# A change to a kernel

A Trainium2 kernel in raw Bass. Each change is traced through the code before it is run; then its result is given, and at the end why.

## The inputs

From the reference program:

~~~python
kernel_name = 'mk_rec_standalone_d1_rec_r8_23d28b'
_drawn_inputs = setup_inputs
def setup_inputs(seed: int=0):
    np.random.seed(seed)
    _w = jnp.asarray
    def _rec_inputs():
        import jax
        import jax.numpy as jnp
        _rk = jax.random.key(seed)
        r_inputs = -0.000611745 + 1.00059 * jax.random.normal(jax.random.fold_in(_rk, 1), (2048, 39, 16), jnp.float32)
        return r_inputs
    r_inputs = _rec_inputs()
    def _L0_rec_setup():
        import jax, jax.numpy as jnp
        import numpy as np
        B, M, K = (512, 39, 16)
        CIN_LAYERS = [128, 128, 128]
        key = jax.random.key(seed)
        ks = jax.random.split(key, 8)
        inputs = jax.random.normal(ks[0], (B, M, K), jnp.float32)
        params = {}
        h = M
        for i, f in enumerate(CIN_LAYERS):
            params[f'W{i}'] = jax.random.normal(ks[1 + 2 * i], (h * M, f), jnp.float32) * 0.05
            params[f'b{i}'] = jnp.zeros((f,), jnp.float32)
            h = f // 2
        out_size = sum((f // 2 for f in CIN_LAYERS))
        params['W_lin'] = jax.random.normal(ks[7], (out_size, 1), jnp.float32) * 0.05
        return {'inputs': inputs, **params}
    _L0_rec_all = _L0_rec_setup()
    _L0_rec_in = {k: v for k, v in _L0_rec_all.items() if k in ('W0', 'b0', 'W1', 'b1', 'W2', 'b2', 'W_lin')}
    del _L0_rec_all
    return {'r_inputs': r_inputs, 'L0_rec_W0': _L0_rec_in['W0'], 'L0_rec_b0': _L0_rec_in['b0'], 'L0_rec_W1': _L0_rec_in['W1'], 'L0_rec_b1': _L0_rec_in['b1'], 'L0_rec_W2': _L0_rec_in['W2'], 'L0_rec_b2': _L0_rec_in['b2'], 'L0_rec_W_lin': _L0_rec_in['W_lin']}
def setup_inputs(seed=0):
    import zlib
    import numpy as np
    out = dict(_drawn_inputs(seed))
    spreads = {'L0_rec_b0': (0.0, 0.1), 'L0_rec_b1': (0.0, 0.1), 'L0_rec_b2': (0.0, 0.458)}
    factors = {}
    for name, (base, spread) in spreads.items():
        noise = np.random.default_rng([zlib.crc32(name.encode()), seed]).standard_normal(out[name].shape)
        drawn = base * np.exp(spread * noise) if base else spread * noise
        out[name] = jnp.asarray(drawn.astype(out[name].dtype))
    for name, factor in factors.items():
        out[name] = (out[name] * factor).astype(out[name].dtype)
    return out
~~~

## The kernel

This version passes the check below.

~~~python
from contextlib import ExitStack
import concourse.bass as bass
from concourse import mybir
F32 = mybir.dt.float32
ALU = mybir.AluOpType
ACT = mybir.ActivationFunctionType
P = 128
QUAD = 32
BANK = 512
def cin_kernel(nc, x, w0, w0_mirror, w1, w2, b0, b1, b2, w_lin, out, dims):
    BATCH, M, K, F = dims
    HALF = F // 2
    NBLK = x.shape[0]
    NB = x.shape[2]
    BB = NB // K
    D = (M + 1) // 2
    DPC = P // M
    C0 = (D - 2) // DPC
    IC = M - QUAD
    ROWS0 = [DPC * M + (IC if c < 2 else 0) for c in range(C0)]
    QPT = P // QUAD
    T = M // QPT
    T2, T1 = T, T + 1
    CHUNKS = [(0, t) for t in range(T)] + [(0, T2)] + [(1, t) for t in range(T)] + [(0, T1)]
    CH = len(CHUNKS)
    ORDER = [CH - 1] + list(range(CH - 1))
    RUNS = [(0, 1), (1, 1), (2, 2), (4, 2), (6, 2), (8, 2), (10, 1), (11, 1), (12, 2), (14, 2), (16, 2), (18, 2)]
    RUN_OF = [n for n, (_, w) in enumerate(RUNS) for _ in range(w)]
    NR = len(RUNS)
    X0_GROUPS = [(0, 1), (1, 2), (2, 4), (4, C0)]
    XB_GROUPS = [(0, 1), (1, 3), (3, 5), (5, T)]
    NH = NB // BANK
    RING = 10
    U = 2
    assert NH == 2 and 2 * CH % RING == 0 and NBLK % U == 0 and HALF == 2 * QUAD and M == QPT * T + 3
    assert D == DPC * C0 + 2 and DPC * M + IC <= P
    STEPS = NBLK // U
    ROT_LOADS = [DPC + 1, DPC + 1, DPC, DPC]
    BC_T1, BC_T2 = len(XB_GROUPS), len(XB_GROUPS) + 1
    BC_LOADS = [QPT] * len(XB_GROUPS) + [1, 2]
    SMALL = 7
    TAIL_RUNS, TAIL = 8, 12
    LAST = NBLK - 1
    assert BATCH == P // QUAD * BANK
    with ExitStack() as ctx:
        def sb(name, shape):
            return ctx.enter_context(nc.sbuf_tensor(name, shape, F32))
        def ps(name, shape):
            return ctx.enter_context(nc.psum_tensor(name, shape, F32))
        def sem(name):
            return ctx.enter_context(nc.semaphore(name))
        w0_sb = sb("w0_sb", [P, C0 + 1, F])
        w1_sb = sb("w1_sb", [P, CH, F])
        w2_sb = sb("w2_sb", [P, CH, HALF])
        bias = sb("bias", [P, 3])
        wl_col = sb("wl_col", [P, 2])
        ones = sb("ones", [P, QUAD])
        x_rep = sb("x_rep", [P, NB])
        x_rot = sb("x_rot", [P, C0, NB])
        x_seed = sb("x_seed", [P, NB])
        x_rep_s = sb("x_rep_s", [P, BANK])
        x_rot_s = sb("x_rot_s", [P, BANK])
        x_bc = sb("x_bc", [P, U, T + 2, NB])
        prev = [[sb(f"prev{l}{a}", [P, NB]) for a in range(2)] for l in (1, 2)]
        prod = sb("prod", [P, RING, NB])
        w0m_sb = prod[:, RING - 1, 0:(C0 + 1) * F].rearrange("p (c f) -> p c f", f=F)
        res01 = [sb("res01", [P, NB]), x_seed]
        res2 = sb("res2", [P, BANK])
        sum01 = sb("sum01", [P, BB])
        sum2 = sb("sum2", [P, BB])
        pool01 = sb("pool01", [P, BATCH])
        pool2 = sb("pool2", [P, BB + BATCH])
        y_sb = x_seed[:, 0:BANK]
        acc0 = ps("acc0", [P, NH, BANK])
        acc1 = ps("acc1", [P, NH, BANK])
        acc2 = ps("acc2", [P, BANK])
        acc_y = ps("acc_y", [P, BANK])
        w0_loaded = sem("w0_loaded")
        w0_cleared = sem("w0_cleared")
        w0_ready = sem("w0_ready")
        w1_loaded = sem("w1_loaded")
        w2_loaded = sem("w2_loaded")
        w2_ready = sem("w2_ready")
        small_loaded = sem("small_loaded")
        ones_ready = sem("ones_ready")
        split_loaded = sem("split_loaded")
        pairs_asked = sem("pairs_asked")
        rep_loaded = sem("rep_loaded")
        seed_cleared = sem("seed_cleared")
        seed_loaded = sem("seed_loaded")
        seed_spread = sem("seed_spread")
        rot_loaded = [sem(f"rot_loaded{g}") for g in range(len(X0_GROUPS))]
        bc_loaded = [[sem(f"bc_loaded{u}{g}") for g in range(len(XB_GROUPS) + 2)]
                     for u in range(U)]
        prod0_ready = sem("prod0_ready")
        prod_ready = sem("prod_ready")
        chunk_used = sem("chunk_used")
        split_used = sem("split_used")
        acc0_full = sem("acc0_full")
        prev_ready = [sem(f"prev{l}_ready") for l in (1, 2)]
        res01_ready = sem("res01_ready")
        res2_ready = sem("res2_ready")
        res2_cleared = sem("res2_cleared")
        sum01_ready = sem("sum01_ready")
        sum2_ready = sem("sum2_ready")
        pooled = sem("pooled")
        y_ready = sem("y_ready")
        y_copied = sem("y_copied")
        y_stored = sem("y_stored")
        block = ctx.enter_context(nc.Block())
        @block.sync
        def _(sp):
            def rows_of(i, first, ap, col=0):
                base = x[i, first:first + 1, col:NB]
                return bass.AP(tensor=base.tensor, offset=base.offset, ap=ap)
            def load_split(i):
                for h in range(NH):
                    rows = slice(HALF * h, HALF * h + HALF)
                    src = rows_of(i, IC, [[NB, QUAD], [0, 2], [1, BANK]], BANK * h)
                    sp.dma_start(x_rep_s[rows, :], src).then_inc(split_loaded, 16)
                    src = rows_of(i, IC + D - 2, [[NB, QUAD], [NB, 2], [1, BANK]], BANK * h)
                    sp.dma_start(x_rot_s[rows, :], src).then_inc(split_loaded, 16)
            def load_pairs(i):
                for r, n in ((0, 48), (48, 48), (96, ROWS0[0] - 96)):
                    sp.dma_start(x_rep[r:r + n, :], x[i, r % M:r % M + n, :]).then_inc(rep_loaded, 16)
                for g, (c0, c1) in enumerate(X0_GROUPS):
                    for d in range(DPC):
                        src = rows_of(i, DPC * c0 + d, [[NB, M], [DPC * NB, c1 - c0], [1, NB]])
                        sp.dma_start(x_rot[M * d:M * d + M, c0:c1, :], src).then_inc(rot_loaded[g], 16)
                    if g < 2:
                        src = x[i, D - 2 + g:D - 2 + g + IC, :]
                        sp.dma_start(x_rot[DPC * M:DPC * M + IC, g, :], src).then_inc(rot_loaded[g], 16)
            def load_bc(i, u):
                for g, (t0, t1) in enumerate(XB_GROUPS):
                    for q in range(QPT):
                        src = rows_of(i, QPT * t0 + q, [[0, QUAD], [QPT * NB, t1 - t0], [1, NB]])
                        sp.dma_start(x_bc[QUAD * q:QUAD * q + QUAD, u, t0:t1, :], src).then_inc(bc_loaded[u][g], 16)
                for q in range(2):
                    src = rows_of(i, QPT * T + q, [[0, HALF], [1, NB]])
                    sp.dma_start(x_bc[HALF * q:HALF * q + HALF, u, T2, :], src).then_inc(bc_loaded[u][BC_T2], 16)
                src = rows_of(i, M - 1, [[0, P], [1, NB]])
                sp.dma_start(x_bc[:, u, T1, :], src).then_inc(bc_loaded[u][BC_T1], 16)
            load_split(0)
            load_pairs(0)
            sp.dma_start(w1_sb[:], w1).then_inc(w1_loaded, 16)
            sp.dma_start(w2_sb[:], w2).then_inc(w2_loaded, 16)
            sp.wait_ge(split_used, 1)
            load_split(1)
            sp.wait_ge(acc0_full, 1)
            load_pairs(1)
            load_bc(1, 1)
            sp.wait_ge(split_used, 2)
            load_split(2)
            sp.wait_ge(acc0_full, 2)
            load_pairs(2)
            sp.wait_ge(prod_ready, 2 * NR)
            load_bc(2, 0)
            sp.wait_ge(split_used, 3)
            load_split(3)
            sp.wait_ge(acc0_full, 3)
            load_pairs(3)
            sp.wait_ge(prod_ready, 4 * NR)
            load_bc(3, 1)
            with sp.Fori(1, STEPS - 1) as j:
                for u in range(U):
                    i = j * U + u
                    sp.wait_ge(split_used, i + 2)
                    load_split(i + 2)
                    sp.wait_ge(acc0_full, i + 2)
                    sp.sem_inc(pairs_asked, 1)
                    load_pairs(i + 2)
                    sp.wait_ge(prod_ready, i * (2 * NR) + 2 * NR)
                    load_bc(i + 2, u)
            sp.wait_ge(y_copied, 1)
            y_rows = x_seed[0:P - QUAD + 1:QUAD, 0:BANK]
            sp.dma_start(out, y_rows).then_inc(y_stored, 16)
            sp.wait_ge(y_stored, 16)
        @block.vector
        def _(dve):
            def seed(t):
                rows = ((0, HALF, T), (HALF, P, T + 1)) if t == T2 else ((0, P, T + 2 if t == T1 else t),)
                for r0, r1, row in rows:
                    nc.vector.stream_shuffle(x_bc[r0:r1, 0, t, :], x_seed[r0:r1, :],
                                             [row] * QUAD).then_inc(seed_spread, 1)
            def product_split(i):
                dve.wait_ge(split_loaded, i * (32 * NH) + 32 * NH)
                nc.vector.tensor_tensor(x_rot_s[:], x_rot_s[:], x_rep_s[:], ALU.mult).then_inc(prod0_ready, 1)
            def products0(i, seeds=()):
                dve.wait_ge(rep_loaded, i * (16 * 3) + 16 * 3)
                for g, (c0, c1) in enumerate(X0_GROUPS):
                    dve.wait_ge(rot_loaded[g], i * (16 * ROT_LOADS[g]) + 16 * ROT_LOADS[g])
                    for c in range(c0, c1):
                        r = x_rot[0:ROWS0[c], c, :]
                        nc.vector.tensor_tensor(r, r, x_rep[0:ROWS0[c], :], ALU.mult).then_inc(prod0_ready, 1)
                        if c < len(seeds):
                            seed(seeds[c])
            def product(layer, n, u, phase=0):
                pos, w = RUNS[n]
                a, t = CHUNKS[ORDER[pos]]
                s = (phase + pos) % RING
                old, new = prev[layer - 1][a], x_bc[:, u, t, :]
                if w == 2:
                    twice = old[:].rearrange("p (o n) -> p o n", o=1).to_broadcast([P, w, NB])
                    mul = nc.vector.tensor_tensor(prod[:, s:s + w, :], twice, x_bc[:, u, t:t + w, :], ALU.mult)
                elif layer == 1 and t == T1:
                    for h in range(NH):
                        k, cols = slice(HALF * h, HALF * h + HALF), slice(BANK * h, BANK * h + BANK)
                        mul = nc.vector.tensor_tensor(prod[k, s, cols], old[k, cols], new[k, cols], ALU.mult)
                else:
                    mul = nc.vector.tensor_tensor(prod[:, s, :], old[:], new, ALU.mult)
                mul.then_inc(prod_ready, 1)
            def products1_seeded():
                spread = {0: 1, 1: 2, 2: 4, 3: 6, 4: 8, 5: 10, 6: 12}
                late = {2: (6,), 3: (7, 8), 4: (T2,)}
                for n, (pos, w) in enumerate(RUNS):
                    if n in spread:
                        dve.wait_ge(seed_spread, spread[n])
                    if pos in (0, 11):
                        dve.wait_ge(prev_ready[0], 1 if pos == 0 else 2)
                    dve.wait_ge(chunk_used, pos + w)
                    product(1, n, 0)
                    for t in late.get(n, ()):
                        seed(t)
            def products1(i, u, loads, first, phase=0):
                group = {t0: g for g, (t0, _) in enumerate(XB_GROUPS)}
                group[T1], group[T2] = BC_T1, BC_T2
                for n, (pos, w) in enumerate(RUNS):
                    a, t = CHUNKS[ORDER[pos]]
                    if a == 0 and t in group:
                        dve.wait_ge(bc_loaded[u][group[t]], loads * (16 * BC_LOADS[group[t]]))
                    if pos in (0, 11):
                        dve.wait_ge(prev_ready[0], i * 2 + (1 if pos == 0 else 2))
                    dve.wait_ge(chunk_used, first + pos + w)
                    product(1, n, u, phase)
            def products2(i, u, first, part=range(NR)):
                for n in part:
                    pos, w = RUNS[n]
                    if pos in (0, 11):
                        dve.wait_ge(prev_ready[1], i * 2 + (1 if pos == 0 else 2))
                    dve.wait_ge(chunk_used, first + pos + w)
                    product(2, n, u)
            def channel_sum(total, res):
                return nc.vector.tensor_reduce(total[:], res[:].rearrange("p (k b) -> p b k", b=BB),
                                               mybir.AxisListType.X, ALU.add)
            def channel_sum01(i, a):
                dve.wait_ge(res01_ready, i * 2 + 3)
                channel_sum(sum01, res01[a]).then_inc(sum01_ready, 1)
            def channel_sum2(i):
                dve.wait_ge(res2_ready, i + 1)
                channel_sum(sum2, res2).then_inc(sum2_ready, 1)
            nc.vector.memset(ones[:], 1.0).then_inc(ones_ready, 1)
            nc.vector.memset(res2[:], 0.0).then_inc(res2_cleared, 1)
            dve.sem_inc(sum01_ready, 2)
            dve.wait_ge(w0_loaded, 32)
            nc.vector.memset(w0m_sb[0:M, 0, :], 0.0).then_inc(w0_cleared, 1)
            dve.wait_ge(w0_cleared, 1)
            nc.vector.tensor_tensor(w0_sb[:], w0_sb[:], w0m_sb, ALU.add).then_inc(w0_ready, 1)
            product_split(0)
            dve.wait_ge(seed_loaded, 16 * 2 * QPT)
            products0(0, [T1, 0, 1, 2, 3])
            seed(4)
            seed(5)
            products1_seeded()
            channel_sum2(0)
            product_split(1)
            products0(1)
            products2(0, 0, CH)
            product_split(2)
            products1(1, 1, 1, 2 * CH)
            channel_sum2(1)
            products0(2)
            channel_sum01(0, 0)
            products2(1, 1, 3 * CH)
            with dve.Fori(1, STEPS - 1) as j:
                for u in range(U):
                    i = j * U + u
                    product_split(i + 1)
                    products1(i, u, j + u, i * (2 * CH))
                    channel_sum2(i)
                    products0(i + 1)
                    channel_sum01(i - 1, 1 - u)
                    products2(i, u, i * (2 * CH) + CH)
            n = (LAST - 1) * (2 * CH)
            product_split(LAST)
            products1(LAST - 1, 0, STEPS - 1, n)
            channel_sum2(LAST - 1)
            products0(LAST)
            channel_sum01(LAST - 2, 1)
            products2(LAST - 1, 0, n + CH, range(TAIL_RUNS))
            products1(LAST, 1, STEPS, n + CH + TAIL, TAIL)
            products2(LAST - 1, 0, n + 2 * CH, range(TAIL_RUNS, NR))
            channel_sum01(LAST - 1, 0)
            products2(LAST, 1, n + 3 * CH)
            channel_sum2(LAST)
            channel_sum01(LAST, 1)
            channel_sum2(NBLK)
            dve.wait_ge(y_ready, 1)
            nc.vector.tensor_copy(y_sb, acc_y[:]).then_inc(y_copied, 1)
        @block.gpsimd
        def _(pool):
            nc.gpsimd.memset(x_seed[:], 0.0).then_inc(seed_cleared, 1)
            pool.wait_ge(seed_cleared, 1)
            pool.wait_ge(w2_loaded, 16)
            nc.gpsimd.memset(w2_sb[HALF:P, CH - 1, :], 0.0).then_inc(w2_ready, 1)
        @block.tensor
        def _(pe):
            def split(acc, w, rhs, start, stop):
                for h in range(NH):
                    k = slice(HALF * h, HALF * h + HALF)
                    mm = nc.tensor.matmul(acc[:, h, :], w[k, :], rhs[h], start=start, stop=stop)
                return mm
            def full(acc, w, rhs, start, stop):
                for h in range(NH):
                    mm = nc.tensor.matmul(acc[:, h, :], w, rhs[:, BANK * h:BANK * h + BANK], start=start, stop=stop)
                return mm
            def keep_warm(n):
                for _ in range(n):
                    nc.tensor.matmul(acc_y[:], res2[:, 0:P], res2[:], start=True, stop=True)
            def layer0_split(i):
                pe.wait_ge(prod0_ready, i * (C0 + 1) + 1)
                split(acc0, w0_sb[:, C0, :], [x_rot_s[0:HALF, :], x_rot_s[HALF:P, :]],
                      True, False).then_inc(split_used, 1)
            def layer0(i):
                for c in range(C0):
                    pe.wait_ge(prod0_ready, i * (C0 + 1) + c + 2)
                    k = ROWS0[c]
                    mm = full(acc0, w0_sb[0:k, c, :], x_rot[0:k, c, :], False, c == C0 - 1)
                mm.then_inc(acc0_full, 1)
            def layer1(i, runs, phase=0, ahead=True):
                pe.wait_ge(res01_ready, i * 2 + 1)
                for pos, c in enumerate(ORDER):
                    pe.wait_ge(prod_ready, runs + RUN_OF[pos] + 1)
                    s = (phase + pos) % RING
                    if pos == 0:
                        split(acc1, w1_sb[:, c, :], [prod[0:HALF, s, 0:BANK], prod[HALF:P, s, BANK:NB]],
                              True, False).then_inc(chunk_used, 1)
                        if ahead:
                            pe.wait_ge(res01_ready, i * 2 + 2)
                            layer0_split(i + 1)
                    else:
                        full(acc1, w1_sb[:, c, :], prod[:, s, :], False, pos == CH - 1).then_inc(chunk_used, 1)
            def layer2(i, runs, part=range(CH)):
                pe.wait_ge(res2_ready, i + 1)
                for pos in part:
                    pe.wait_ge(prod_ready, runs + RUN_OF[pos] + 1)
                    for h in range(NH):
                        mm = nc.tensor.matmul(acc2[HALF * h:HALF * h + HALF, :], w2_sb[:, ORDER[pos], :],
                                              prod[:, pos % RING, BANK * h:BANK * h + BANK],
                                              start=(pos == 0), stop=(pos == CH - 1))
                    mm.then_inc(chunk_used, 1)
            pe.sem_inc(chunk_used, RING)
            pe.wait_ge(res2_cleared, 1)
            keep_warm(5)
            pe.wait_ge(w0_ready, 1)
            layer0_split(0)
            layer0(0)
            keep_warm(4)
            pe.wait_ge(w1_loaded, 16)
            layer1(0, 0, ahead=False)
            pe.wait_ge(res01_ready, 2)
            layer0_split(1)
            layer0(1)
            pe.wait_ge(w2_ready, 1)
            layer2(0, NR)
            layer1(1, 2 * NR)
            layer0(2)
            layer2(1, 3 * NR)
            with pe.Fori(1, STEPS - 1) as j:
                for u in range(U):
                    i = j * U + u
                    layer1(i, i * (2 * NR))
                    layer0(i + 1)
                    layer2(i, i * (2 * NR) + NR)
            n = (LAST - 1) * (2 * NR)
            layer1(LAST - 1, n)
            layer0(LAST)
            layer2(LAST - 1, n + NR, range(TAIL))
            layer1(LAST, n + NR + TAIL_RUNS, TAIL, ahead=False)
            layer2(LAST - 1, n + 2 * NR, range(TAIL, CH))
            layer2(LAST, n + 3 * NR)
            pe.wait_ge(ones_ready, 1)
            for g, (pool, skip) in enumerate(((pool01, 0), (pool2, BB))):
                pe.wait_ge(pooled, 2 * NBLK + g)
                for q in range(P // QUAD):
                    mm = nc.tensor.matmul(acc_y[QUAD * q:QUAD * q + QUAD, :], ones[:],
                                          pool[:, skip + BANK * q:skip + BANK * q + BANK],
                                          start=(g == 0), stop=(g == 1))
            mm.then_inc(y_ready, 1)
        @block.scalar
        def _(act):
            def spread(dst, acc, layer):
                src = acc[HALF:P, :, :].rearrange("p h n -> p (h n)")
                for g in range(2):
                    op = nc.scalar.activation(dst[0][HALF * g:HALF * g + HALF, :], src, ACT.Relu,
                                              bias=bias[HALF:P, layer:layer + 1])
                op.then_inc(prev_ready[layer], 1)
                for q in range(QPT):
                    h = HALF + QUAD * ((q + 1) % 2)
                    op = nc.scalar.activation(dst[1][QUAD * q:QUAD * q + QUAD, :],
                                              acc[h:h + QUAD, :, :].rearrange("p h n -> p (h n)"), ACT.Relu,
                                              bias=bias[h:h + QUAD, layer:layer + 1])
                op.then_inc(prev_ready[layer], 1)
            def keep01(acc, layer, a):
                nc.scalar.activation(res01[a][HALF * layer:HALF * layer + HALF, :],
                                     acc[0:HALF, :, :].rearrange("p h n -> p (h n)"), ACT.Relu,
                                     bias=bias[0:HALF, layer:layer + 1]).then_inc(res01_ready, 1)
            def evacuate0(i, a):
                act.wait_ge(acc0_full, i + 1)
                spread(prev[0], acc0, 0)
                act.wait_ge(sum01_ready, i + 1)
                keep01(acc0, 0, a)
            def evacuate1(i, a, used):
                act.wait_ge(chunk_used, used + RING)
                spread(prev[1], acc1, 1)
                keep01(acc1, 1, a)
            def evacuate2(i, used):
                act.wait_ge(chunk_used, used + RING)
                act.wait_ge(sum2_ready, i + 1)
                nc.scalar.activation(res2[:], acc2[:], ACT.Relu, bias=bias[:, 2:3]).then_inc(res2_ready, 1)
            def weigh(pool, column, total, g):
                act.wait_ge(small_loaded, 16 * SMALL)
                nc.scalar.activation(pool[:, bass.ds(column, BB)], total[:], ACT.Copy,
                                     scale=wl_col[:, g:g + 1]).then_inc(pooled, 1)
            def weigh01(i):
                act.wait_ge(sum01_ready, i + 3)
                weigh(pool01, i * BB, sum01, 0)
            def weigh2(i):
                act.wait_ge(sum2_ready, i + 1)
                weigh(pool2, i * BB, sum2, 1)
            act.dma_start(w0_sb[:], w0).then_inc(w0_loaded, 16)
            act.dma_start(w0m_sb, w0_mirror).then_inc(w0_loaded, 16)
            act.wait_ge(seed_cleared, 1)
            for q in range(QPT):
                base = x[0, q:q + 1, :]
                rows = bass.AP(tensor=base.tensor, offset=base.offset, ap=[[QPT * NB, T], [1, NB]])
                act.dma_start(x_seed[QUAD * q:QUAD * q + T, :], rows).then_inc(seed_loaded, 16)
                act.dma_start(x_seed[QUAD * q + T:QUAD * q + T + 3, :], x[0, QPT * T:M, :]).then_inc(seed_loaded, 16)
            act.dma_start(bias[:, 0:1], b0).then_inc(small_loaded, 16)
            act.dma_start(bias[:, 1:2], b1).then_inc(small_loaded, 16)
            for g in range(2):
                act.dma_start(bias[HALF * g:HALF * g + HALF, 2:3], b2[0:HALF, :]).then_inc(small_loaded, 16)
                act.dma_start(wl_col[HALF * g:HALF * g + HALF, 1:2],
                              w_lin[2 * HALF:3 * HALF, :]).then_inc(small_loaded, 16)
            act.dma_start(wl_col[:, 0:1], w_lin[0:2 * HALF, :]).then_inc(small_loaded, 16)
            act.sem_inc(res01_ready, 1)
            act.wait_ge(res2_cleared, 1)
            nc.scalar.activation(sum2[0:1, 0:1], res2[0:1, 0:1], ACT.Relu)
            act.sem_inc(res2_ready, 1)
            act.wait_ge(small_loaded, 16 * SMALL)
            evacuate0(0, 0)
            for i in range(U):
                weigh2(i)
                evacuate1(i, i, i * (2 * CH) + CH)
                evacuate0(i + 1, 1 - i)
                if i > 0:
                    weigh01(i - 1)
                evacuate2(i, i * (2 * CH) + 2 * CH)
            with act.Fori(1, STEPS - 1) as j:
                for u in range(U):
                    i = j * U + u
                    weigh2(i)
                    evacuate1(i, u, i * (2 * CH) + CH)
                    evacuate0(i + 1, 1 - u)
                    weigh01(i - 1)
                    evacuate2(i, i * (2 * CH) + 2 * CH)
            n = (LAST - 1) * (2 * CH)
            weigh2(LAST - 1)
            evacuate1(LAST - 1, 0, n + CH)
            weigh01(LAST - 2)
            evacuate0(LAST, 1)
            act.wait_ge(prod_ready, (LAST - 1) * (2 * NR) + 3 * NR)
            evacuate1(LAST, 1, n + 2 * CH + TAIL)
            weigh01(LAST - 1)
            evacuate2(LAST - 1, n + 3 * CH)
            weigh2(LAST)
            evacuate2(LAST, n + 4 * CH)
            weigh01(LAST)
            weigh2(NBLK)
def kernel(r_inputs, L0_rec_W0, L0_rec_b0, L0_rec_W1, L0_rec_b1, L0_rec_W2, L0_rec_b2, L0_rec_W_lin):
    import numpy as np
    import concourse.bacc as bacc
    from concourse.bass_utils import run_bass_kernel_spmd
    x, W0, W1, W2 = (np.asarray(a) for a in (r_inputs, L0_rec_W0, L0_rec_W1, L0_rec_W2))
    BATCH, M, K = x.shape
    F = W0.shape[1]
    H = F // 2
    BB = 1024 // K
    D = (M + 1) // 2
    xb = x.reshape(BATCH // BB, BB, M, K).transpose(0, 2, 3, 1).reshape(BATCH // BB, M, K * BB)
    xb = np.concatenate([xb, xb[:, 0:D - 1]], axis=1)
    C0, IC = 6, M - 32
    c, p = np.meshgrid(np.arange(C0), np.arange(128), indexing="ij")
    extra = (p >= 3 * M) & (c < 2) & (p < 3 * M + IC)
    d, i = np.where(extra, D - 2 + c, 3 * c + np.minimum(p // M, 2)), p % M
    split = np.arange(128) % 64
    d = np.concatenate([d, D - 2 + split[None] % 2]).T
    i = np.concatenate([i, IC + split[None] // 2]).T
    W0 = W0.reshape(M, M, F)
    w0, w0_mirror = W0[i, (i + d) % M], W0[(i + d) % M, i]
    T = M // 4
    chunks = [(0, t) for t in range(T + 1)] + [(1, t) for t in range(T)] + [(0, T + 1)]
    q, r = np.divmod(np.arange(128), 32)
    h = np.stack([32 * ((q + a) % 2) + r for a, _ in chunks], axis=1)
    m = np.stack([4 * t + q if t < T else 4 * T + q // 2 if t == T else 0 * q + M - 1 for _, t in chunks], axis=1)
    w1, w2 = W1[h * M + m], W2[h * M + m][:, :, 0:H]
    ins = {"x": xb, "w0": w0, "w0_mirror": w0_mirror, "w1": w1, "w2": w2,
           "b0": np.asarray(L0_rec_b0).reshape(F, 1), "b1": np.asarray(L0_rec_b1).reshape(F, 1),
           "b2": np.asarray(L0_rec_b2).reshape(F, 1), "w_lin": np.asarray(L0_rec_W_lin)}
    nc = bacc.Bacc("TRN2", target_bir_lowering=False, num_devices=1, dynamic_dma_scratch_size=1024)
    arrays, args = {}, []
    for name, v in ins.items():
        arrays[name] = np.ascontiguousarray(v)
        args.append(nc.dram_tensor(name, v.shape, mybir.dt.from_np(v.dtype), kind="ExternalInput").ap())
    args.append(nc.dram_tensor("out", (4, BATCH // 4), F32, kind="ExternalOutput").ap())
    cin_kernel(nc, *args, (BATCH, M, K, F))
    r = run_bass_kernel_spmd(nc, [arrays], core_ids=[0])
    return r.results[0]["out"].reshape(BATCH, 1)
~~~

## The check

Each version is built for the chip and then run in the instruction-level simulator with its race detector on. The run must end, and the outputs must be finite and agree with the reference within bounds. A version can fail by a data race, a semaphore race, a deadlock, NaN or inf, wrong values, a read of memory that it has not written, or a refusal by the build. The simulator fills memory that was never written with NaN and refuses most reads of bytes that still belong to an earlier tile.

## Change 1, to the kernel above

~~~diff
--- before.py
+++ after.py
@@ -68,19 +68,18 @@
         res2 = sb("res2", [P, BANK])
         sum01 = sb("sum01", [P, BB])
         sum2 = sb("sum2", [P, BB])
-        pool01 = sb("pool01", [P, BATCH])
-        pool2 = sb("pool2", [P, BB + BATCH])
+        pool = sb("pool", [P, BATCH])
+        left2 = sb("left2", [P, NB])
         y_sb = x_seed[:, 0:BANK]
         acc0 = ps("acc0", [P, NH, BANK])
         acc1 = ps("acc1", [P, NH, BANK])
-        acc2 = ps("acc2", [P, BANK])
+        acc2 = ps("acc2", [P, U, BANK])
         acc_y = ps("acc_y", [P, BANK])
         w0_loaded = sem("w0_loaded")
         w0_cleared = sem("w0_cleared")
         w0_ready = sem("w0_ready")
         w1_loaded = sem("w1_loaded")
         w2_loaded = sem("w2_loaded")
-        w2_ready = sem("w2_ready")
         small_loaded = sem("small_loaded")
         ones_ready = sem("ones_ready")
         split_loaded = sem("split_loaded")
@@ -97,13 +96,15 @@
         chunk_used = sem("chunk_used")
         split_used = sem("split_used")
         acc0_full = sem("acc0_full")
+        acc2_full = sem("acc2_full")
         prev_ready = [sem(f"prev{l}_ready") for l in (1, 2)]
         res01_ready = sem("res01_ready")
         res2_ready = sem("res2_ready")
         res2_cleared = sem("res2_cleared")
         sum01_ready = sem("sum01_ready")
         sum2_ready = sem("sum2_ready")
-        pooled = sem("pooled")
+        pooled01 = sem("pooled01")
+        pooled2 = sem("pooled2")
         y_ready = sem("y_ready")
         y_copied = sem("y_copied")
         y_stored = sem("y_stored")
@@ -145,8 +146,8 @@
             sp.dma_start(w1_sb[:], w1).then_inc(w1_loaded, 16)
             sp.dma_start(w2_sb[:], w2).then_inc(w2_loaded, 16)
             sp.wait_ge(split_used, 1)
+            sp.wait_ge(acc0_full, 1)
             load_split(1)
-            sp.wait_ge(acc0_full, 1)
             load_pairs(1)
             load_bc(1, 1)
             sp.wait_ge(split_used, 2)
@@ -199,10 +200,13 @@
                 a, t = CHUNKS[ORDER[pos]]
                 s = (phase + pos) % RING
                 old, new = prev[layer - 1][a], x_bc[:, u, t, :]
-                if w == 2:
+                if layer == 2 and t == T1:
+                    k = slice(HALF * u, HALF * u + HALF)
+                    mul = nc.vector.tensor_tensor(left2[k, :], old[k, :], new[k, :], ALU.mult)
+                elif w == 2:
                     twice = old[:].rearrange("p (o n) -> p o n", o=1).to_broadcast([P, w, NB])
                     mul = nc.vector.tensor_tensor(prod[:, s:s + w, :], twice, x_bc[:, u, t:t + w, :], ALU.mult)
-                elif layer == 1 and t == T1:
+                elif t == T1:
                     for h in range(NH):
                         k, cols = slice(HALF * h, HALF * h + HALF), slice(BANK * h, BANK * h + BANK)
                         mul = nc.vector.tensor_tensor(prod[k, s, cols], old[k, cols], new[k, cols], ALU.mult)
@@ -237,20 +241,33 @@
                     pos, w = RUNS[n]
                     if pos in (0, 11):
                         dve.wait_ge(prev_ready[1], i * 2 + (1 if pos == 0 else 2))
-                    dve.wait_ge(chunk_used, first + pos + w)
+                    if pos > 0:
+                        dve.wait_ge(chunk_used, first + pos + w)
                     product(2, n, u)
             def channel_sum(total, res):
                 return nc.vector.tensor_reduce(total[:], res[:].rearrange("p (k b) -> p b k", b=BB),
                                                mybir.AxisListType.X, ALU.add)
             def channel_sum01(i, a):
                 dve.wait_ge(res01_ready, i * 2 + 3)
+                dve.wait_ge(pooled01, i + 1)
                 channel_sum(sum01, res01[a]).then_inc(sum01_ready, 1)
+                dve.wait_ge(sum01_ready, i + 3)
+                nc.vector.tensor_scalar(pool[:, bass.ds(i * BB, BB)], sum01[:], wl_col[:, 0:1], None,
+                                        ALU.mult).then_inc(pooled01, 1)
             def channel_sum2(i):
-                dve.wait_ge(res2_ready, i + 1)
+                dve.wait_ge(res2_ready, i + 2)
+                dve.wait_ge(pooled2, i + 1)
                 channel_sum(sum2, res2).then_inc(sum2_ready, 1)
+                dve.wait_ge(sum2_ready, i + 1)
+                dve.wait_ge(pooled01, i + 2)
+                column = pool[:, bass.ds(i * BB, BB)]
+                nc.vector.scalar_tensor_tensor(column, sum2[:], wl_col[:, 1:2], column, ALU.mult,
+                                               ALU.add).then_inc(pooled2, 1)
             nc.vector.memset(ones[:], 1.0).then_inc(ones_ready, 1)
             nc.vector.memset(res2[:], 0.0).then_inc(res2_cleared, 1)
             dve.sem_inc(sum01_ready, 2)
+            dve.sem_inc(pooled01, 1)
+            dve.sem_inc(pooled2, 1)
             dve.wait_ge(w0_loaded, 32)
             nc.vector.memset(w0m_sb[0:M, 0, :], 0.0).then_inc(w0_cleared, 1)
             dve.wait_ge(w0_cleared, 1)
@@ -261,14 +278,13 @@
             seed(4)
             seed(5)
             products1_seeded()
-            channel_sum2(0)
             product_split(1)
             products0(1)
             products2(0, 0, CH)
             product_split(2)
             products1(1, 1, 1, 2 * CH)
-            channel_sum2(1)
             products0(2)
+            dve.wait_ge(small_loaded, 16 * SMALL)
             channel_sum01(0, 0)
             products2(1, 1, 3 * CH)
             with dve.Fori(1, STEPS - 1) as j:
@@ -276,32 +292,30 @@
                     i = j * U + u
                     product_split(i + 1)
                     products1(i, u, j + u, i * (2 * CH))
-                    channel_sum2(i)
+                    channel_sum2(i - 2)
                     products0(i + 1)
                     channel_sum01(i - 1, 1 - u)
                     products2(i, u, i * (2 * CH) + CH)
             n = (LAST - 1) * (2 * CH)
             product_split(LAST)
             products1(LAST - 1, 0, STEPS - 1, n)
-            channel_sum2(LAST - 1)
+            channel_sum2(LAST - 3)
             products0(LAST)
             channel_sum01(LAST - 2, 1)
             products2(LAST - 1, 0, n + CH, range(TAIL_RUNS))
             products1(LAST, 1, STEPS, n + CH + TAIL, TAIL)
+            channel_sum2(LAST - 2)
             products2(LAST - 1, 0, n + 2 * CH, range(TAIL_RUNS, NR))
             channel_sum01(LAST - 1, 0)
             products2(LAST, 1, n + 3 * CH)
+            channel_sum2(LAST - 1)
+            channel_sum01(LAST, 1)
             channel_sum2(LAST)
-            channel_sum01(LAST, 1)
-            channel_sum2(NBLK)
             dve.wait_ge(y_ready, 1)
             nc.vector.tensor_copy(y_sb, acc_y[:]).then_inc(y_copied, 1)
         @block.gpsimd
         def _(pool):
             nc.gpsimd.memset(x_seed[:], 0.0).then_inc(seed_cleared, 1)
-            pool.wait_ge(seed_cleared, 1)
-            pool.wait_ge(w2_loaded, 16)
-            nc.gpsimd.memset(w2_sb[HALF:P, CH - 1, :], 0.0).then_inc(w2_ready, 1)
         @block.tensor
         def _(pe):
             def split(acc, w, rhs, start, stop):
@@ -339,15 +353,23 @@
                             layer0_split(i + 1)
                     else:
                         full(acc1, w1_sb[:, c, :], prod[:, s, :], False, pos == CH - 1).then_inc(chunk_used, 1)
-            def layer2(i, runs, part=range(CH)):
-                pe.wait_ge(res2_ready, i + 1)
+            def layer2(i, u, runs, part=range(1, CH)):
+                if part[0] == 1:
+                    pe.wait_ge(res2_ready, i)
                 for pos in part:
                     pe.wait_ge(prod_ready, runs + RUN_OF[pos] + 1)
                     for h in range(NH):
-                        mm = nc.tensor.matmul(acc2[HALF * h:HALF * h + HALF, :], w2_sb[:, ORDER[pos], :],
+                        mm = nc.tensor.matmul(acc2[HALF * h:HALF * h + HALF, u, :], w2_sb[:, ORDER[pos], :],
                                               prod[:, pos % RING, BANK * h:BANK * h + BANK],
-                                              start=(pos == 0), stop=(pos == CH - 1))
-                    mm.then_inc(chunk_used, 1)
+                                              start=(pos == 1), stop=False)
+                    mm.then_inc(chunk_used, 2 if pos == 1 else 1)
+            def layer2_left(blocks=range(U)):
+                for u in blocks:
+                    k = slice(HALF * u, HALF * u + HALF)
+                    for h in range(NH):
+                        mm = nc.tensor.matmul(acc2[HALF * h:HALF * h + HALF, u, :], w2_sb[k, CH - 1, :],
+                                              left2[k, BANK * h:BANK * h + BANK], start=False, stop=True)
+                mm.then_inc(acc2_full, 1)
             pe.sem_inc(chunk_used, RING)
             pe.wait_ge(res2_cleared, 1)
             keep_warm(5)
@@ -360,31 +382,33 @@
             pe.wait_ge(res01_ready, 2)
             layer0_split(1)
             layer0(1)
-            pe.wait_ge(w2_ready, 1)
-            layer2(0, NR)
+            pe.wait_ge(w2_loaded, 16)
+            layer2(0, 0, NR)
             layer1(1, 2 * NR)
             layer0(2)
-            layer2(1, 3 * NR)
+            layer2(1, 1, 3 * NR)
+            layer2_left()
             with pe.Fori(1, STEPS - 1) as j:
                 for u in range(U):
                     i = j * U + u
                     layer1(i, i * (2 * NR))
                     layer0(i + 1)
-                    layer2(i, i * (2 * NR) + NR)
+                    layer2(i, u, i * (2 * NR) + NR)
+                layer2_left()
             n = (LAST - 1) * (2 * NR)
             layer1(LAST - 1, n)
             layer0(LAST)
-            layer2(LAST - 1, n + NR, range(TAIL))
+            layer2(LAST - 1, 0, n + NR, range(1, TAIL))
             layer1(LAST, n + NR + TAIL_RUNS, TAIL, ahead=False)
-            layer2(LAST - 1, n + 2 * NR, range(TAIL, CH))
-            layer2(LAST, n + 3 * NR)
+            layer2(LAST - 1, 0, n + 2 * NR, range(TAIL, CH))
+            layer2_left([0])
+            layer2(LAST, 1, n + 3 * NR)
+            layer2_left([1])
             pe.wait_ge(ones_ready, 1)
-            for g, (pool, skip) in enumerate(((pool01, 0), (pool2, BB))):
-                pe.wait_ge(pooled, 2 * NBLK + g)
-                for q in range(P // QUAD):
-                    mm = nc.tensor.matmul(acc_y[QUAD * q:QUAD * q + QUAD, :], ones[:],
-                                          pool[:, skip + BANK * q:skip + BANK * q + BANK],
-                                          start=(g == 0), stop=(g == 1))
+            pe.wait_ge(pooled2, 1 + NBLK)
+            for q in range(P // QUAD):
+                mm = nc.tensor.matmul(acc_y[QUAD * q:QUAD * q + QUAD, :], ones[:],
+                                      pool[:, BANK * q:BANK * q + BANK], start=True, stop=True)
             mm.then_inc(y_ready, 1)
         @block.scalar
         def _(act):
@@ -413,20 +437,10 @@
                 act.wait_ge(chunk_used, used + RING)
                 spread(prev[1], acc1, 1)
                 keep01(acc1, 1, a)
-            def evacuate2(i, used):
-                act.wait_ge(chunk_used, used + RING)
-                act.wait_ge(sum2_ready, i + 1)
-                nc.scalar.activation(res2[:], acc2[:], ACT.Relu, bias=bias[:, 2:3]).then_inc(res2_ready, 1)
-            def weigh(pool, column, total, g):
-                act.wait_ge(small_loaded, 16 * SMALL)
-                nc.scalar.activation(pool[:, bass.ds(column, BB)], total[:], ACT.Copy,
-                                     scale=wl_col[:, g:g + 1]).then_inc(pooled, 1)
-            def weigh01(i):
-                act.wait_ge(sum01_ready, i + 3)
-                weigh(pool01, i * BB, sum01, 0)
-            def weigh2(i):
-                act.wait_ge(sum2_ready, i + 1)
-                weigh(pool2, i * BB, sum2, 1)
+            def evacuate2(i, u, full):
+                act.wait_ge(acc2_full, full)
+                act.wait_ge(sum2_ready, i)
+                nc.scalar.activation(res2[:], acc2[:, u, :], ACT.Relu, bias=bias[:, 2:3]).then_inc(res2_ready, 1)
             act.dma_start(w0_sb[:], w0).then_inc(w0_loaded, 16)
             act.dma_start(w0m_sb, w0_mirror).then_inc(w0_loaded, 16)
             act.wait_ge(seed_cleared, 1)
@@ -449,33 +463,23 @@
             act.wait_ge(small_loaded, 16 * SMALL)
             evacuate0(0, 0)
             for i in range(U):
-                weigh2(i)
                 evacuate1(i, i, i * (2 * CH) + CH)
                 evacuate0(i + 1, 1 - i)
-                if i > 0:
-                    weigh01(i - 1)
-                evacuate2(i, i * (2 * CH) + 2 * CH)
             with act.Fori(1, STEPS - 1) as j:
                 for u in range(U):
                     i = j * U + u
-                    weigh2(i)
+                    evacuate2(i - 2, u, j)
                     evacuate1(i, u, i * (2 * CH) + CH)
                     evacuate0(i + 1, 1 - u)
-                    weigh01(i - 1)
-                    evacuate2(i, i * (2 * CH) + 2 * CH)
             n = (LAST - 1) * (2 * CH)
-            weigh2(LAST - 1)
+            evacuate2(LAST - 3, 0, STEPS - 1)
             evacuate1(LAST - 1, 0, n + CH)
-            weigh01(LAST - 2)
             evacuate0(LAST, 1)
+            evacuate2(LAST - 2, 1, STEPS - 1)
             act.wait_ge(prod_ready, (LAST - 1) * (2 * NR) + 3 * NR)
             evacuate1(LAST, 1, n + 2 * CH + TAIL)
-            weigh01(LAST - 1)
-            evacuate2(LAST - 1, n + 3 * CH)
-            weigh2(LAST)
-            evacuate2(LAST, n + 4 * CH)
-            weigh01(LAST)
-            weigh2(NBLK)
+            evacuate2(LAST - 1, 0, STEPS)
+            evacuate2(LAST, 1, STEPS + 1)
 def kernel(r_inputs, L0_rec_W0, L0_rec_b0, L0_rec_W1, L0_rec_b1, L0_rec_W2, L0_rec_b2, L0_rec_W_lin):
     import numpy as np
     import concourse.bacc as bacc
~~~

### Trace

1. Hunks in order.
- Buffers: `pool01` and `pool2` become `pool` [128,2048] and `left2` [128,1024]. `acc2` grows to two banks.
- Semaphores: `w2_ready` and `pooled` go. `acc2_full`, `pooled01` and `pooled2` come.
- SP: `load_split(1)` moves behind `acc0_full >= 1`.
- DVE `product`: layer 2, T1 writes half of `left2`. `products2` drops the chunk wait at pos 0.
- DVE sums: the weighing moves here from ACT, and `channel_sum2` lags two blocks.
- GpSimd: the zeroing of `w2_sb` goes.
- PE: `layer2` starts at pos 1 in bank u, with `layer2_left` after it. The final matmul reads one `pool`.
- ACT: `evacuate2` is delayed and every `weigh` is removed.

2. Constants: NBLK=32, CH=20, NR=12, RING=10, T1=10, STEPS=16, LAST=31. PSUM: 2+2+2+1 = 7 banks of 8. SBUF: 16640 B per partition leave and 12288 B arrive, so use falls. The GpSimd parameter named `pool` shadows only its own function; the DVE and PE bodies see the tensor.

3. SP: can the moved wait lock? `acc0_full` 1 needs `products0(0)` and `layer0(0)`, which read only block 0 data. `product_split(1)` comes after them on DVE. No cycle.

4. Is the T1 chunk still right in value? `h = 32*((q+a)%2)+r` with a=0 gives channels 0..63 on both partition halves, and m is M-1 everywhere, so `w2_sb[0:64,19]` equals `w2_sb[64:128,19]`. `prev[1][0]` holds the same 64 rows in both halves. Block u uses `left2[k]` with `w2_sb[k, CH - 1, :]`, each exactly one 64-row contraction. The old zeroing is unneeded, and PE waits `w2_loaded >= 16` itself. Both DVE inputs start in one quadrant, 0 or 64.

5. Chunk accounting. `mm.then_inc(chunk_used, 2 if pos == 1 else 1)` gives 2+18 = 20 per layer 2. DVE pos 1 waits first+2, that is first-8 chunks used, so slot 1 (chunk first-9) is free. Pos 10 (slot 0) waits first+11, meaning first+1 used; the count jumps from first to first+2 once pos 1 is consumed, whose product was issued earlier. No lock. The prior slot 0 user, chunk first-10, is long done. Tail: `range(1, TAIL)` adds 2+10 = 12, matching `TAIL`; then 20, then 8.

6. Does PE read `left2` before it is written? Pos 1 waits `runs + RUN_OF[1] + 1` = runs+2, so run 0, which increments `prod_ready` through the same `mul`, is complete. `layer2_left` follows.

7. Does DVE overwrite `left2` too early, since pos 0 has lost its wait? Before `products2(2)`, `products1(2)` ends with `chunk_used >= 80+20`, which means 90 minus initial 10 or more: chunk count 90 used, ten chunks of `layer1(2)`. Those matmuls follow `layer2_left()` on PE, and the Trainium skill's TensorE page states that matmuls start and complete in program order. The same holds for i=28. The odd half is written at i=3 after the read that closed block 1. In the tail `layer2_left([0])` reads rows 0:64 while `products2(31,1)` writes rows 64:128. Ordered.

8. `acc2` banks. `layer2(i)` waits `res2_ready >= i`. The semaphore holds 1 from `act.sem_inc`, and `evacuate2(k)` makes it k+2, so i means block i-2 is evacuated. i=0 and 1 need none; i=2 needs 2; i=30 needs 30 from block 28; i=31 needs 31 from block 29. The part starting at 12 continues block 30 and needs no new wait. Different banks separate `evacuate2(30,0)` from `layer2(31,1)`.

9. Accumulation flags. `start=(pos == 1)` in bank u clears the quadrants of half h only, as the PSUM page describes. Nothing else starts in that bank before `layer2_left` adds with start=False and stop=True. Full 128-row matmuls precede the half-row ones; u=0 and u=1 lefts target different banks, so two row tiles do not meet in one bank.

10. `acc2_full`: 1 after the prologue, then 14 trips (j=1..14) give 15 = STEPS-1, and the tail gives 16 and 17. `evacuate2(i - 2, u, j)` at j=1 waits 1 for blocks 0 and 1; j=14 waits 14 for 26 and 27; the tail uses 15, 15, 16, 17 for 28, 29, 30, 31. Parities match banks 0,1,0,1.

11. `res2` reuse. `evacuate2(i)` waits `sum2_ready >= i`, that is `channel_sum2(i-1)`. Block 0 has no earlier sum; its overwrite of the zeros read by `keep_warm` is ordered by `acc2_full`. The first ACT write of `sum2[0:1, 0:1]` precedes `evacuate2(0)` on ACT's strict FIFO queue, and `channel_sum2(0)` now waits 2.

12. New DVE chains. `channel_sum01(0)`: `pooled01 >= 1` from `sem_inc`; the reduce brings `sum01_ready` to 3, waited as i+3; `tensor_scalar` makes `pooled01` 2. The same-engine read after write has a semaphore, which the VectorE page requires. `channel_sum2(0)` waits `pooled01 >= 2` before updating the column in place, and `sum2_ready >= 1` before reading `sum2`. The next reduce waits `pooled2`, closing the reuse. `wl_col` is covered by `dve.wait_ge(small_loaded, 16 * SMALL)`. Final counts: `pooled01` 33, `pooled2` 33 = 1+NBLK, which PE awaits.

13. Removed ACT waits. `evacuate1(i)` overwrites `prev[1]` after all of `layer1(i)` is used, hence after `layer2(i-1)`, whose products have read it. `res01` reuse keeps `sum01_ready >= i+1`. In the tail `prod_ready` still waits for all 36 runs.

14. Cycle test. Middle, i=4: ACT's `evacuate2(2)` needs `layer2(3)`, which needs `res2_ready >= 3` from `evacuate2(1)` at i=3, whose `sum2_ready >= 1` comes from DVE trip 2. DVE's `channel_sum2(2)` comes after `products1(4)`, whose `prev[0]` was filled at ACT trip 3. Tail: DVE's `channel_sum2(29)` needs `evacuate2(29)`, placed before ACT's wait for the last four runs; that evacuation needs `channel_sum2(28)`, earlier. `channel_sum2(30)` has `pooled01` 32 ready. Each end is reached.

15. Output: `pool` holds sum01·w0 + sum2·w1, and one ones-matmul with start and stop both True sums 128 partitions, equal to the two former groups. `y_sb` over `x_seed` is written after `y_ready`, behind the last read of `res01[1]`.

16. No fault follows from the lines. The riskiest new access is the unguarded write of `left2` at pos 0, closed by `dve.wait_ge(chunk_used, first + pos + w)` in the preceding `products1`. Residual doubt lies in register-offset operands on DVE, whose builder rules are not shown. The forecast is a pass.

Verdict before the run: it passes the check (chance of passing: 88 in 100).

### Result

The version passed the check.

## Why change 1 passed

A near version failed with a data race:

~~~text
RaceCondition: Single-core race (core 0)
READ(res2) without proper synchronization with prior op WRITE(res2) which is Activation instruction #54, but this READ is only synchronized with Activation instructions through #53.
Prior Instruction I-2340 : ACT Activation wait:S[sum2_ready]>=R[Activation_tmp_2337] out=[dt.float32@res2_set:[[512, 128], [1, 512]]] in=[dt.float32@acc2_set:[[1024, 128], [1, 512]], dt.float32@bias_set+2:[[3, 128], [1, 1]], 1, 0] func=ActivationFunctionType.Relu  update:S[res2_ready]++1
[cut]
~~~

From that version to this one:

~~~diff
--- before.py
+++ after.py
@@ -256,5 +256,5 @@
                                         ALU.mult).then_inc(pooled01, 1)
             def channel_sum2(i):
-                dve.wait_ge(res2_ready, i + 1)
+                dve.wait_ge(res2_ready, i + 2)
                 dve.wait_ge(pooled2, i + 1)
                 channel_sum(sum2, res2).then_inc(sum2_ready, 1)
~~~

The easiest place to break is the handoff of `res2` from ACT to DVE. `act.sem_inc(res2_ready, 1)` sets the semaphore to 1, and `evacuate2(k)` then raises it to k+2. DVE's `channel_sum2(k)` therefore needs k+2, which is `dve.wait_ge(res2_ready, i + 2)`.

The near version waited `i + 1`. Its sum of block k was ordered only after `evacuate2(k-1)`, while `evacuate2(k)`, which waits only for `acc2_full` and `sum2_ready >= k`, could still be writing. The message says this: the READ of `res2` is synchronized through Activation #53, but the write is Activation #54 (I-2340), the Relu from `acc2` that increments `res2_ready`. The message does not name the reader; it is likely the `tensor_reduce` in `channel_sum2`.

The same `i + 1` was right in the original kernel. There `channel_sum2(i)` summed block i-1, whose evacuation made the count i+1; the call for 0 summed zeros, and the results went one column group late, skipped by `BB`. The change drops that shift, so the wait must rise by one.

The rule, from the code's counts and the message: a consumer that is ordered after its producer only by a wait on that producer's semaphore must wait for at least the value its own producer reaches, initial increment included.

The trace in hindsight. The decisive facts are in step 8 (`evacuate2(k)` makes `res2_ready` k+2) and step 11 ("`channel_sum2(0)` now waits 2"). Step 11 states the wait for block 0 only and never says that the old offset would race; step 16 ranked `left2` as riskiest instead.

False: step 7, "90 minus initial 10 or more". The wait is 100, and 100 minus the initial 10 gives 90 chunks used; its conclusion stands. The other counts recompute correctly.

The doubt in step 16 over register-offset operands on DVE is settled for the build and the simulator; a chip run is not run.

To carry over. When a change removes a one-block lag between a producer and its consumer, recompute each wait between them from the semaphore's starting increments. Check that it names the producer's own block and not the one before.
